# A change to a kernel

A Trainium2 kernel in raw Bass. Each change is traced through the code before it is run; then its result is given, and at the end why.

## The inputs

From the reference program:

~~~python
kernel_name = 'mk_gnn_resnorm_d4_gnn_r32_96f92c'
~~~

The reference program's inputs, by name, type and shape:

~~~text
x: float32 [50000, 128]
src: int32 [25000]
dst: int32 [25000]
edge_attr_128: float32 [25000, 128]
L0_gnn_W: float32 [128, 128]
L0_gnn_b: float32 [128]
L0_gnn_gamma: float32 [128]
L0_gnn_beta: float32 [128]
L1_gnn_weight: float32 [128, 128]
L1_gnn_bias: float32 [128]
L2_gnn_Wq: float32 [128, 128]
L2_gnn_bq: float32 [128]
L2_gnn_Wk: float32 [128, 128]
L2_gnn_bk: float32 [128]
L2_gnn_Wv: float32 [128, 128]
L2_gnn_bv: float32 [128]
L2_gnn_Wo: float32 [128, 128]
L2_gnn_bo: float32 [128]
L2_gnn_Wc: float32 [128, 8]
L2_gnn_bc: float32 [8]
L2_gnn_W1: float32 [128, 512]
L2_gnn_b1: float32 [512]
L2_gnn_W2: float32 [512, 128]
L2_gnn_b2: float32 [128]
L2_gnn_g1: float32 [128]
L2_gnn_be1: float32 [128]
L2_gnn_g2: float32 [128]
L2_gnn_be2: float32 [128]
L3_gnn_W: float32 [128, 128]
L3_gnn_b: float32 [128]
L3_gnn_alpha: float32 []
L3_gnn_gamma: float32 [128]
L3_gnn_beta: float32 [128]
~~~

## The kernel

This version passes the check below. Parts that the changes do not touch are left out, as marked.

~~~python
from contextlib import ExitStack
import concourse.bass as bass
from concourse import mybir
F32 = mybir.dt.float32
BF16 = mybir.dt.bfloat16
FP16 = mybir.dt.float16
I32 = mybir.dt.int32
ALU = mybir.AluOpType
ACT = mybir.ActivationFunctionType
AX = mybir.AxisListType
P = 128
D = 128
N = 50000
E = 25000
NH = 8
HD = D // NH
T = 200
EP = T * P
SC = 4
RE = P - 2
ET = T * RE
TB = 100
GT = 4
EG = T // GT
NJ = 8
NG = N // (P * NJ)
TAILP = (N - NG * P * NJ) // NJ
NCOL = (NG + 1) * NJ
PAD_ID = (NG + 1) * P * NJ - 1
EPS = 1e-5
BIG = 1.0e30
FAR = 1 << 20
def after(n, k=1):
    return n * k + k
class Ctx:
    def __init__(self, nc, stack):
        self.nc, self.stack = nc, stack
        self.sems = []
        self.dram = {}
    def sb(self, stack, name, shape, dt=F32):
        return stack.enter_context(self.nc.sbuf_tensor(name, shape, dt))
    def ps(self, stack, name, shape, dt=F32):
        return stack.enter_context(self.nc.psum_tensor(name, shape, dt))
    def sem(self, stack, name):
        return stack.enter_context(self.nc.semaphore(name))
def clear_semaphores(nc, sems):
    with nc.Block() as block:
        @block.gpsimd
        def _(pool):
            for s in sems:
                pool.sem_clear(s)
def fill(k, eng, table, rows, filled):
    for n in range(NG + 1):
        eng.dma_start(node_rows(table, n, tail(n)), rows[0:tail(n), :, :]).then_inc(filled, 16)
# ... lines 55 to 57 left out
        rows = k.sb(st, "ids_rows_i", [TB, 2, 2, P], I32)
        rows_f = k.sb(st, "ids_rows_f", [TB, 2, 2, P])
        low = k.sb(st, "ids_low_i", [TB, 2, 2, P], I32)
# ... lines 61 to 66 left out
        loaded = k.sem(st, "ids_loaded")
        step = k.sem(st, "ids_step")
        turned = k.sem(st, "ids_turned")
# ... lines 70 to 110 left out
            def _(pe):
                pe.wait_ge(step, 3)
                for a in range(2):
                    for b in range(2):
                        nc.tensor.transpose(pt[:, a, 0, b * TB:(b + 1) * TB], rows_f[:, a, b, :], k.ident[0:TB, 0:TB])
                        last = nc.tensor.transpose(pt[:, a, 1, b * TB:(b + 1) * TB], low_f[:, a, b, :],
                                                   k.ident[0:TB, 0:TB])
                last.then_inc(turned, 1)
# ... lines 119 to 127 left out
        step = k.sem(st, "cst_step")
        with nc.Block() as block:
            @block.gpsimd
            def _(pool):
                nc.gpsimd.iota(it[:, :], pattern=[[1, P]], base=0, channel_multiplier=0).then_inc(made, 1)
                nc.gpsimd.iota(ih[:, :], pattern=[[1, NCOL]], base=0, channel_multiplier=0).then_inc(made, 1)
                nc.gpsimd.iota(ip[:, :], pattern=[[0, 1]], base=0, channel_multiplier=1).then_inc(made, 1)
# ... lines 135 to 163 left out
        scan = k.sb(st, "cnt_scan", [P, NCOL])
        count = k.sb(st, "cnt_count", [P, NCOL])
# ... lines 166 to 170 left out
        whole = k.sb(st, "cnt_whole", [P, NCOL])
# ... lines 172 to 174 left out
        step = k.sem(st, "cnt_step")
# ... lines 176 to 180 left out
            def _(sp):
                for table in (k.agg, k.x3):
                    fill(k, sp, table, k.zeros[:, :].rearrange("p (j d) -> p j d", j=NJ), filled)
                sp.wait_ge(filled, 32 * (NG + 1))
# ... lines 185 to 223 left out
            def _(act):
                act.wait_ge(step, 3)
                nc.scalar.activation(root[:, :], k.degree[:, :], ACT.Sqrt).then_inc(rooted, 1)
# ... lines 227 to 268 left out
        turned = k.ps(st, "rank_turned", [P, 4, P])
# ... lines 270 to 460 left out
        cols = k.sb(st, tag + "_cols", [P, 4, T])
        same = k.sb(st, tag + "_same", [P, T])
        pt = k.ps(st, tag + "_pt", [P, 4, 512])
        s = {x: k.sem(st, f"{tag}_{x}") for x in ("loaded", "stored", "step", "turned", "shifted")}
# ... lines 465 to 486 left out
                        nc.vector.tensor_copy(row3[:, :, c, :], row4[:, :, :, c]).then_inc(s["step"], 1)
                    dve.wait_ge(s["turned"], 1)
                    for c in range(3):
                        nc.vector.tensor_copy(cols[:, c, :], pt[:, c, 0:T]).then_inc(s["step"], 1)
                    dve.wait_ge(s["step"], 7)
                    nc.vector.tensor_copy(order.id_col[:, :], cols[:, 0, :]).then_inc(s["step"], 1)
                    nc.vector.tensor_copy(order.eid[:, :], cols[:, 2, :]).then_inc(s["step"], 1)
# ... lines 494 to 496 left out
                nc.vector.tensor_copy(cols[:, 3, :], pt[:, 3, 0:T]).then_inc(s["step"], 1)
# ... lines 498 to 509 left out
                nc.vector.tensor_copy(order.last_idx[:, :], cols[:, 3, :]).then_inc(s["step"], 1)
# ... lines 511 to 520 left out
                    pe.sem_inc(s["turned"], 1)
# ... lines 522 to 526 left out
SS = 3
def segment_sum_phase(k, order, table, width, index, dest, tag, weigh, project=None, bias=None,
                      beside=None):
# ... lines 530 to 532 left out
        rows = k.sb(st, tag + "_rows", [P, SS, GT, width])
# ... lines 534 to 549 left out
        got, put = k.gathered, k.scattered
# ... lines 551 to 557 left out
        sems = list(s.values())
# ... lines 559 to 712 left out
    def __init__(self, id_row, id_col, prev_col, last_idx, payload=None, eid=None):
        self.id_row, self.id_col, self.prev_col, self.last_idx = id_row, id_col, prev_col, last_idx
        self.payload, self.eid = payload, eid
class Chain:
    def __init__(self, eng, sem, steps):
        self.eng, self.sem, self.steps = eng, sem, steps
    def begin(self, n):
        self.n, self.count = n, 0
    def link(self, ins):
        self.count += 1
        ins.then_inc(self.sem, 1)
        self.eng.wait_ge(self.sem, self.n * self.steps + self.count)
# ... lines 725 to 744 left out
def node_rows(table, n, p, width=D):
    at = slice(n * P * NJ, n * P * NJ + p * NJ) if isinstance(n, int) else bass.ds(n * (P * NJ), P * NJ)
    return table[at, :].rearrange("(p j) d -> p j d", p=p)
def tail(n):
    return P if n < NG else TAILP
class Linear:
    def __init__(self, k, st, tag, weight, bias=None, cols=NJ, out=None, spare=None):
        self.k, self.weight, self.bias, self.cols = k, weight, bias, cols
        banks = cols // 4
        self.turned_ps = spare or [k.ps(st, f"{tag}_tps{b}", [P, 4, P]) for b in range(banks)]
        self.out = out or [k.ps(st, f"{tag}_out{b}", [P, 4, D]) for b in range(banks)]
        self.turned_sb = k.sb(st, f"{tag}_tsb", [P, cols, P])
        self.turned = k.sem(st, tag + "_turned")
        self.copied = k.sem(st, tag + "_copied")
        self.made = k.sem(st, tag + "_made")
        self.free = k.sem(st, tag + "_free")
        self.sems = [self.turned, self.copied, self.made, self.free]
# ... lines 762 to 789 left out
    def __init__(self, k, st, tag, cols=NJ, eps=EPS, factor=1.0, slots=2, floor=None):
        self.k, self.cols, self.eps, self.factor, self.floor = k, cols, eps, factor, floor
        self.stats = k.sb(st, tag + "_stats", [P, slots, cols, 6])
        self.mean, self.gap, self.var, self.root, self.scale, self.shift = (
            k.sb(st, f"{tag}_{x}", [P, slots, cols]) for x in ("mean", "gap", "var", "root", "scale", "shift"))
        self.bias = k.sb(st, tag + "_bias", [P, 1])
# ... lines 796 to 798 left out
        self.shifted = k.sem(st, tag + "_shifted")
        self.steps = k.sem(st, tag + "_steps")
        self.set = k.sem(st, tag + "_set")
        self.sems = [self.seen, self.rooted, self.scaled, self.shifted, self.steps, self.set]
# ... lines 803 to 823 left out
    def square_root(self, act, n, u, p):
        act.wait_ge(self.seen, n + 1)
        act.wait_ge(self.set, 1)
        if self.floor is not None:
            self.k.nc.scalar.activation(self.root[0:p, u, :], self.var[0:p, u, :], ACT.Sqrt).then_inc(self.rooted, 1)
            return
        self.k.nc.scalar.activation(self.root[0:p, u, :], self.var[0:p, u, :], ACT.Sqrt, bias=self.bias[0:p, 0:1],
                                    scale=self.factor / D).then_inc(self.rooted, 1)
# ... lines 832 to 853 left out
        def keep(name, shape, dt=F32):
# ... lines 855 to 865 left out
        def passing(name, shape, dt=F32):
# ... lines 867 to 872 left out
        self.ps = k.ps(inner, "pre_ps", [P, 512])
        self.w_ps = k.ps(inner, "pre_w_ps", [P, 512])
        self.loaded, self.step, self.made, self.exp = (k.sem(inner, "pre_" + x) for x in ("loaded", "step", "made", "exp"))
        self.sems = [self.loaded, self.step, self.made, self.exp]
# ... lines 877 to 898 left out
    def tensor(self, n):
        k, pe = self.k, self.k.nc.tensor
        if n == 14:
            pe.wait_ge(self.loaded, self.all_in)
            pe.matmul(self.ps[0:3, 0:3 * D], self.be1[:, :], self.w[:, :, :].rearrange("p i d -> p (i d)"), start=True,
                      stop=True)
            pe.transpose(self.w_ps[:, 0:D], self.mean_w[:, :], k.ident[:, :]).then_inc(self.made, 1)
    def scalar(self):
        self.k.nc.scalar.wait_ge(self.loaded, self.all_in)
        self.k.nc.scalar.activation(self.k.mean_mix[:, 1:2], self.k.mean_mix[:, 0:1], ACT.Exp, scale=-1.0)\
            .then_inc(self.exp, 1)
# ... lines 910 to 1001 left out
            def _(pool):
                send_payloads(k, pool, s["used"])
# ... lines 1004 to 1055 left out
            def _(act):
                ready.scalar()
                act.wait_ge(s["pstep"], 4)
                nc.scalar.activation(work[:, 0, :], vb[:, 0:D], ACT.Sqrt, bias=k.eps[:, 0:1]).then_inc(s["astep"], 1)
# ... lines 1060 to 1085 left out
def split_biases(k, st, tag, biases, parts=None):
# ... lines 1087 to 1091 left out
        step = k.sem(inner, tag + "_step")
# ... lines 1093 to 1118 left out
CS = 4
# ... lines 1120 to 1143 left out
        norm = Norm(k, st, "cap_norm", eps=EPS / 4, slots=CS)
# ... lines 1145 to 1148 left out
        own = k.sb(st, "cap_own", [P, SC, GT, D])
# ... lines 1150 to 1342 left out
    def __init__(self, k, st):
        self.id_col = k.sb(st, "w_id", [P, T])
        self.own, self.far, self.last = (k.sb(st, "w_" + x, [P, T], I32) for x in ("own", "far", "last"))
# ... lines 1346 to 1351 left out
        cols = k.sb(st, "wo_cols", [P, 3, T])
# ... lines 1353 to 1356 left out
        ends = k.sb(st, "wo_ends", [P, 2, T])
# ... lines 1358 to 1366 left out
            def _(sp):
                for rows, first in ((row4, 0), (next4, 1)):
                    sp.dma_start(rows[:, :, :, :], k.sorted4[first:first + ET, :]
                                 .rearrange("(b r e) c -> r b e c", b=2, e=RE)).then_inc(s["loaded"], 16)
# ... lines 1371 to 1386 left out
                v.tensor_copy(row3[:, :, 2, 0:RE], next4[:, :, :, 0]).then_inc(s["rows"], 1)
# ... lines 1388 to 1439 left out
RT = 2 * GT
RU = T // RT
RF = 3
# ... lines 1443 to 1447 left out
def routing_phase(k, wide, steps):
    nc = k.nc
    with ExitStack() as st:
        def sb(name, shape, dt=F32):
            return k.sb(st, "ro_" + name, shape, dt)
        mask = sb("mask", [P, RF, RT, RE])
        far = sb("far", [P, RF, RT, D])
        both = sb("both", [P, RF, RT, D])
# ... lines 1456 to 1458 left out
        dots, logs, inv, score, weight = (sb(x, [P, 2, RT * NH]) for x in ("dots", "logs", "inv", "score", "weight"))
# ... lines 1460 to 1464 left out
        end_ps = k.ps(st, "ro_end", [P, RT, D])
# ... lines 1466 to 1473 left out
        sems = list(s.values())
# ... lines 1475 to 1481 left out
        own, sent = y, far
# ... lines 1483 to 1499 left out
        with nc.Block() as block:
# ... lines 1501 to 1587 left out
                def values(step):
                    def stage(n):
                        g, u = (step - 1) * RU + n, ((step - 1) * RU + n) % RF
                        pool.wait_ge(s[f"both_in{u}"], nth(g))
                        pool.wait_ge(s["weighed"], RU + g + 1)
                        pool.wait_ge(s["summed"], g + 1)
                        nc.gpsimd.tensor_tensor(by_head(k.vals[real, n * RT:(n + 1) * RT, :]),
                                                by_head(both[real, u, :, :]), per_head(weight[real, n % 2, :], RE),
                                                ALU.mult).then_inc(s["valued"], 1)
                    return stage
# ... lines 1598 to 1612 left out
            def _(dve):
# ... lines 1614 to 1616 left out
                def first_scores(n):
# ... lines 1618 to 1627 left out
                    ids = wide.id_col[:, n * RT:(n + 1) * RT].unsqueeze(2).broadcast_to([P, RT, RE])
# ... lines 1629 to 1651 left out
                def project(step):
# ... lines 1653 to 1686 left out
            def _(act):
                nc.scalar.preload_act_table_set("natural_log_exp_and_others")
                def first_weights(n):
# ... lines 1690 to 1693 left out
                    nc.scalar.activation(weight[:, w, :], dots[:, w, :], ACT.Exp).then_inc(s["weighed"], 1)
                def copy_ends(step):
                    def stage(n):
# ... lines 1697 to 1699 left out
                        nc.scalar.activation(end_out[:, :, :], end_ps[0:2, :, :], ACT.Copy).then_inc(s["end_copied"], 1)
# ... lines 1701 to 1707 left out
                def squares(step):
                    def stage(n):
# ... lines 1710 to 1715 left out
                        nc.scalar.activation(y[real, w, :, :], acc[w][real, :, :], ACT.Copy).then_inc(s["copied"], 1)
# ... lines 1717 to 1735 left out
                def weigh(step):
                    def stage(n):
# ... lines 1738 to 1740 left out
                        nc.scalar.activation(weight[real, w, :], score[real, w, :], ACT.Exp).then_inc(s["weighed"], 1)
# ... lines 1742 to 1790 left out
        clear_semaphores(nc, sems)
CH = 16
CT = 13
CE = CT * P
CW = T // CT
# ... lines 1796 to 1802 stand in the diff
        rows = k.sb(st, "sc_rows", [P, SC, C, 2 * D])
        attr = k.sb(st, "sc_attr", [P, 2, GT, D])
        xin = k.sb(st, "sc_xin", [P, 2, C, D])
# ... lines 1806 to 1811 left out
        dots = k.sb(st, "sc_dots", [P, GT, NH])
        norm = Norm(k, st, "sc_norm", cols=C, eps=EPS * EPS, factor=1.0 + EPS)
        t_ps = [k.ps(st, f"sc_t{b}", [P, GT, P]) for b in range(3)]
        out_ps = [k.ps(st, f"sc_o{b}", [P, GT, D]) for b in range(3)]
        attr_ps = k.ps(st, "sc_attr_ps", [P, 512])
# ... lines 1817 to 1822 stand in the diff
        full = E // (GT * P)
        assert full % 2 == 0 and full + 2 == EG
        def run(*stages):
            pipeline(EG, *((lambda g, f=f: f(g, g // 2, g % 2, P), lag) for f, lag in stages))
        with nc.Block() as block:
            @block.sync
            def _(sp):
                edge_attr = k.a["edge_attr_128"]
                def load(g, i, u, p):
                    sp.wait_ge(s["attr_free"], g + 1)
                    if not isinstance(g, int) or g < full:
                        at = slice(g * (GT * P), (g + 1) * (GT * P)) if isinstance(g, int) else bass.ds(g * (GT * P), GT * P)
                        sp.dma_start(attr[:, u, :, :], edge_attr[at, :].rearrange("(t p) d -> p t d", p=P))\
                          .then_inc(s[f"attr{u}"], 16)
                    elif g == full:
                        at, left = full * GT * P, E - full * GT * P
# ... lines 1839 to 1843 left out
                    else:
                        sp.sem_inc(s[f"attr{u}"], 16)
                def put(g, i, u, p):
                    sp.wait_ge(s["value"], g + 2)
                    at = slice(g * (GT * P), (g + 1) * (GT * P)) if isinstance(g, int) else bass.ds(g * (GT * P), GT * P)
                    sp.dma_start(k.values[at, 0:D].rearrange("(t p) d -> p t d", p=P), value[:, u, :, :])\
                      .then_inc(s[f"value_put{u}"], 16)
# ... lines 1851 to 1857 stand in the diff
            def _(pool):
                for g in range(EG):
# ... lines 1860 to 1869 left out
            def _(dve):
# ... lines 1871 to 1873 left out
                dve.sem_inc(s["scored"], 1)
# ... lines 1875 to 1881 left out
                def normalise(g, i, u, p):
                    norm.normalise(dve, g, u, P, xn[:, u, :, :], xin[:, u, :, :]).then_inc(s["normed"], 1)
                def score(g, i, u, p):
# ... lines 1885 to 1888 left out
                    nc.vector.tensor_reduce(dots[:, :, :], terms[:, :, :].rearrange("p t (h d) -> p t h d", h=NH),
                                            AX.X, ALU.add).then_inc(s["dots"], 1)
                    dve.wait_ge(s["dots"], g + 1)
                    nc.vector.tensor_tensor(k.scores[:, slice(g * GT, g * GT + GT) if isinstance(g, int) else bass.ds(g * GT, GT), :],
# ... lines 1893 to 1899 stand in the diff
                    act.wait_ge(s["turned"], g + 1)
                    act.wait_ge(s["made"], g + 1)
                    for b in range(2):
                        nc.scalar.activation(x_t[:, b * GT:(b + 1) * GT, :], t_ps[b][:, :, :], ACT.Copy)
                    nc.scalar.activation(attr_t[:, :, :], t_ps[2][:, :, :], ACT.Copy).then_inc(s["copied"], 1)
                def values(g, i, u, p):
                    act.wait_ge(s["made"], g + 2)
                    act.wait_ge(s["scored"], g + 1)
                    nc.scalar.activation(query[:, :, :], out_ps[0][:, :, :], ACT.Copy).then_inc(s["query"], 1)
                    act.wait_ge(s[f"value_put{u}"], i * 16 + 16)
# ... lines 1910 to 1916 stand in the diff
                pe.sem_inc(s["attr_free"], 2)
                def turn(g, i, u, p):
                    pe.wait_ge(s["normed"], g + 1)
                    pe.wait_ge(s["copied"], g + 1)
                    pe.wait_ge(s[f"attr{u}"], i * 16 + 16)
                    for j in range(C):
                        nc.tensor.transpose(t_ps[j // GT][:, j % GT, :], xn[:, u, j, :], k.ident[:, :])
# ... lines 1924 to 1927 left out
                    pe.sem_inc(s["attr_free"], 1)
                def project(g, i, u, p):
                    pe.wait_ge(s["copied"], g + 2)
# ... lines 1931 to 1937 left out
                    add_bias(attr_ps[:, 0:GT * NH], k.bc_parts)
                    for j in range(GT):
                        mm = nc.tensor.matmul(attr_ps[:, j * NH:(j + 1) * NH], attr_t[:, j, :], k.wc[:, :],
                                              start=False, stop=j == GT - 1, skip_group_check=True)
                    mm.then_inc(s["made"], 1)
# ... lines 1943 to 2119 stand in the diff
        self.k = k
        def sb(name, shape):
            return k.sb(st, "si_" + name, shape)
        self.b2 = k.b2
        self.both = sb("both", [P, 2, NJ, 2 * D])
        self.xin, self.x2, self.rest = (sb(x, [P, 2, NJ, D]) for x in ("xin", "x2", "rest"))
        self.norm = Norm(k, st, "si_norm")
        names = ["ready0", "ready1", "added", "x2_made", "rest_made", "x2_put0", "x2_put1", "rest_put0", "rest_put1"]
        self.s = {x: k.sem(st, "si_" + x) for x in names}
        self.sems = list(self.s.values()) + self.norm.sems
# ... lines 2130 to 2133 left out
    def load(self, n):
        s, sp, u = self.s, self.k.nc.sync, n % 2
# ... lines 2136 to 2139 left out
        sp.dma_start(self.both[0:tail(n), u, :, :], node_rows(self.k.layer1, n, tail(n), 2 * D))\
          .then_inc(s[f"ready{u}"], 16)
    def store(self, n):
        s, sp, u = self.s, self.k.nc.sync, n % 2
# ... lines 2144 to 2146 left out
        sp.dma_start(node_rows(self.k.x2, n, tail(n)), self.x2[0:tail(n), u, :, :]).then_inc(s[f"x2_put{u}"], 16)
        sp.wait_ge(s["rest_made"], n + 1)
        sp.dma_start(node_rows(self.k.rest, n, tail(n)), self.rest[0:tail(n), u, :, :]).then_inc(s[f"rest_put{u}"], 16)
    def close_sync(self, sp):
        for what in ("x2_put", "rest_put"):
            sp.wait_ge(self.s[what + "0"], 16 * (NG // 2 + 1))
            sp.wait_ge(self.s[what + "1"], 16 * (NG // 2))
    def open_vector(self, dve):
        self.norm.prepare(dve)
    def add(self, n):
# ... lines 2157 to 2159 left out
        dve.wait_ge(s[f"ready{u}"], n // 2 * 16 + 16)
# ... lines 2161 to 2184 left out
    def normalise(self, n):
# ... lines 2186 to 2191 left out
        self.norm.normalise_on_act(act, n, u, p, self.x2[:, u, :, :], self.xin[:, u, :, :]).then_inc(s["x2_made"], 1)
    def open_tensor(self, pe):
        pass
TL = 3
XS = 4
def transformer_phase(k, by_src):
# ... lines 2198 to 2200 left out
    with ExitStack() as st:
        def sb(name, shape):
            return k.sb(st, "tf_" + name, shape)
        w1, w2, b1, g2, be2 = k.w1, k.w2, k.b1, k.g2, k.be2
        x2, msum, rest = (sb(x, [P, TL, NJ, D]) for x in ("x2", "msum", "rest"))
# ... lines 2206 to 2230 left out
        with nc.Block() as block:
            @block.sync
            def _(sp):
                def load(n):
# ... lines 2235 to 2248 left out
                sp.dma_start(last_id[:, :], by_src.id_row[0:EP].rearrange("(r g e) -> r g e", r=1, e=GT * P)[:, :, GT * P - 1],
                             allow_slow_non_contiguous=True).then_inc(s["last_in"], 16)
# ... lines 2251 to 2276 left out
            def _(dve):
# ... lines 2278 to 2290 left out
                def first(n):
# ... lines 2292 to 2383 left out
        clear_semaphores(nc, [x for norm in norms for x in norm.sems] + list(s.values()))
class OwnPart:
    def __init__(self, k, st):
        nc, a = k.nc, k.a
        self.k = k
        def sb(name, shape):
            return k.sb(st, "op_" + name, shape)
        self.w_t, self.bias, self.beta = k.mean_wt, k.mean_bias, k.mean_beta
        self.gamma, self.mix, self.floor = k.mean_gamma, k.mean_mix, k.mean_floor
        self.x3, self.part, self.own, self.shifted = (sb(x, [P, 2, NJ, D]) for x in ("x3", "part", "own", "shifted"))
# ... lines 2394 to 2399 left out
        self.sems = list(self.s.values()) + self.conv.sems
# ... lines 2401 to 2405 left out
        s, sp, u = self.s, self.k.nc.sync, n % 2
# ... lines 2407 to 2414 left out
        s, sp, u = self.s, self.k.nc.sync, n % 2
# ... lines 2416 to 2422 left out
    def close_sync(self, sp):
        for what in ("own_put", "shift_put"):
            sp.wait_ge(self.s[what + "0"], 16 * (NG // 2 + 1))
            sp.wait_ge(self.s[what + "1"], 16 * (NG // 2))
# ... lines 2427 to 2475 left out
ML = 3
def mean_layer_phase(k, own_part, out):
    nc = k.nc
    with ExitStack() as st:
        def sb(name, shape):
            return k.sb(st, "ml_" + name, shape)
        agg, own, shifted = (sb(x, [P, ML, NJ, D]) for x in ("agg", "own", "shifted"))
# ... lines 2483 to 2490 left out
        with nc.Block() as block:
            @block.sync
            def _(sp):
                def load(tile, table, what, free):
# ... lines 2495 to 2546 left out
            def _(act):
                act.sem_inc(conv.copied, 1)
                def normalise(n):
# ... lines 2550 to 2563 left out
            def _(pe):
                pe.sem_inc(conv.made, 1)
                def turn(n):
                    pe.wait_ge(s[f"agg_in{n % ML}"], nth(n))
                    conv.turn(pe, n, tail(n), agg[:, n % ML, :, :])
                pipeline(NG + 1, (turn, 0), (lambda n: conv.product(pe, n, tail(n)), 0))
        clear_semaphores(nc, [x for norm in norms for x in norm.sems] + conv.sems + list(s.values()))
ROUTING_STEPS = 4
def build(nc, a, out):
# ... lines 2573 to 2575 left out
    with ExitStack() as st:
# ... lines 2577 to 2581 left out
        k.dst_row = nc.dram_tensor("dst_row", (EP + 1,), F32, kind="Internal").ap()
        k.sorted4 = nc.dram_tensor("sorted4", (EP, 4), I32, kind="Internal").ap()
        k.sorted_row = nc.dram_tensor("sorted_row", (EP + 1,), F32, kind="Internal").ap()
        k.agg = nc.dram_tensor("agg", (N, D), F32, kind="Internal").ap()
# ... lines 2586 to 2589 left out
        k.far = nc.dram_tensor("far", (RU, P, RT * D), F32, kind="Internal").ap()
        k.both = nc.dram_tensor("both", (RU, P, RT * D), F32, kind="Internal").ap()
        k.values = nc.dram_tensor("values", (EP, D + NH), F32, kind="Internal").ap()
        k.msum = nc.dram_tensor("msum", (N, D), F32, kind="Internal").ap()
# ... lines 2594 to 2596 left out
        k.own = nc.dram_tensor("own", (N, D), F32, kind="Internal").ap()
        k.shifted = nc.dram_tensor("shifted", (N, D), F32, kind="Internal").ap()
        k.x2 = nc.dram_tensor("x2", (N, D), F32, kind="Internal").ap()
        k.rest = nc.dram_tensor("rest", (N, D), F32, kind="Internal").ap()
# ... lines 2601 to 2607 left out
        k.zeros = k.sb(st, "zeros", [P, NJ * D])
# ... lines 2609 to 2612 left out
        k.ident = k.sb(st, "ident", [P, P])
# ... lines 2614 to 2620 left out
        by_dst = Order(k.dst_row, k.id_col[:, 0, 1, :], k.sb(st, "d_prev", [P, T]), k.sb(st, "d_last", [P, T], I32))
        by_src = Order(k.sorted_row, k.sb(st, "s_id", [P, T]), k.sb(st, "s_prev", [P, T]),
                       k.sb(st, "s_last", [P, T], I32), k.sorted4, k.sb(st, "s_eid", [P, T], I32))
        ready = Prepared(k, st)
# ... lines 2625 to 2627 left out
        k.before = k.sb(early, "before", [P, P])
        k.earlier = k.sb(early, "earlier", [P, P])
# ... lines 2630 to 2647 left out
        with ExitStack() as routing:
            k.end_mask = k.sb(routing, "end_mask", [P, T, 2])
            k.handed = k.sb(routing, "handed", [TB, 2, 2, T])
            wide = Wide(k, routing)
            wide_order_phase(k, wide)
            capsules_phase(k, wide)
# ... lines 2654 to 2661 stand in the diff
                rows[:, :, D:D + NH].unsqueeze(3).broadcast_to([P, GT, NH, HD]), ALU.mult)
        with ExitStack() as second:
            second_input = SecondInput(k, second)
            segment_sum_phase(k, by_src, k.values, D + NH, by_src.eid, k.msum, "msg", by_head, k.wo[:, :],
# ... lines 2666 to 2668 left out
        with ExitStack() as meaning:
# ... lines 2670 to 2690 left out
~~~

## The check

Each version is built for the chip and then run in the instruction-level simulator with its race detector on. The run must end, and the outputs must be finite and agree with the reference within bounds. A version can fail by a data race, a semaphore race, a deadlock, NaN or inf, wrong values, a read of memory that it has not written, or a refusal by the build. The simulator fills memory that was never written with NaN and refuses most reads of bytes that still belong to an earlier tile.

## Change 1, to the kernel above

~~~diff
--- before.py
+++ after.py
@@ -1796,7 +1796,7 @@
 CR = T - CW * CT
 assert CW == CH - 1
 Q = NH * CH
-def scores_phase(k, o):
+def scores_phase(k, o, ends):
     nc = k.nc
     C = 2 * GT
     with ExitStack() as st:
@@ -1817,6 +1817,7 @@
         names = ["attr0", "attr1", "attr_tail", "attr_free", "added", "normed", "turned", "copied",
                  "made", "query", "value", "value_put0", "value_put1", "product", "dots", "scored", "cleared"]
         s = {x: k.sem(st, "sc_" + x) for x in names}
+        ends.begin(st)
         in0 = list(k.gather_base)
         for u in range(SC):
             k.gather_base[u] += (EG + SC - 1 - u) // SC * 32 * GT
@@ -1851,7 +1852,8 @@
                 sp.wait_ge(s["cleared"], 1)
                 for u in range(2):
                     sp.sem_inc(s[f"value_put{u}"], 16)
-                run((load, 0), (put, 3))
+                run((load, 0), (put, 3), (lambda g, i, u, p: ends.sync(g), 0))
+                ends.close_sync()
                 for u in range(2):
                     sp.wait_ge(s[f"value_put{u}"], 16 * (EG // 2) + 16)
             @block.gpsimd
@@ -1893,7 +1895,7 @@
                                             dots[:, :, :],
                                             attr_ps[:, 0:GT * NH].rearrange("p (t h) -> p t h", h=NH),
                                             ALU.add).then_inc(s["scored"], 1)
-                run((normalise, 1), (score, 2), (add, 0))
+                run((normalise, 1), (score, 2), (add, 0), (lambda g, i, u, p: ends.vector(g), 0))
             @block.scalar
             def _(act):
                 def copy(g, i, u, p):
@@ -1910,7 +1912,8 @@
                     nc.scalar.activation(value[:, u, :, :], out_ps[2][:, :, :], ACT.Copy).then_inc(s["value"], 1)
                 act.sem_inc(s["copied"], 1)
                 act.sem_inc(s["value"], 1)
-                run((values, 2), (copy, 1), (lambda g, i, u, p: norm.square_root(act, g, u, p), 0))
+                run((values, 2), (copy, 1), (lambda g, i, u, p: norm.square_root(act, g, u, p), 0),
+                    (lambda g, i, u, p: ends.scalar(g), 0))
             @block.tensor
             def _(pe):
                 pe.sem_inc(s["made"], 1)
@@ -1943,177 +1946,218 @@
                 def add_bias(out, parts):
                     nc.tensor.matmul(out, k.ones_bias[:, :], parts[:, :, :].rearrange("r t d -> r (t d)"), start=True,
                                      stop=False, skip_group_check=True)
-                run((turn, 1), (project, 1))
-        clear_semaphores(nc, norm.sems + list(s.values()))
-def softmax_phase(k, o):
+                run((turn, 1), (project, 1), (lambda g, i, u, p: ends.tensor(g), 0))
+        clear_semaphores(nc, norm.sems + list(s.values()) + ends.sems)
+class EdgeEnds:
+    def __init__(self, k, st, o):
+        def sb(name, shape):
+            return k.sb(st, "ee_" + name, shape)
+        self.k, self.o = k, o
+        self.ids, self.flags = sb("ids", [Q, CE + 2]), sb("flags", [Q, 6])
+        self.keep, self.gate, self.edge, self.far = (sb(x, [Q, 2, CE]) for x in ("keep", "gate", "edge", "far"))
+        self.row, self.row_far = sb("row", [1, 4, Q]), sb("row_far", [1, 4, Q])
+        self.low = sb("low", [Q, 1])
+    def begin(self, st):
+        k = self.k
+        self.bo_rows = k.sb(st, "ee_bo_rows", [P, NJ, D])
+        self.row_ps = k.ps(st, "ee_row_ps", [P, 4, Q])
+        self.s = {x: k.sem(st, "ee_" + x) for x in ("set", "loaded", "kept", "flagged", "rows", "placed", "edged", "bo_in",
+                                                    "msum_filled")}
+        self.sems = list(self.s.values())
+    def sync(self, n):
+        k, s, o, ids = self.k, self.s, self.o, self.ids
+        sp = k.nc.sync
+        if n < NJ:
+            sp.dma_start(self.bo_rows[:, n, :], k.a["L2_gnn_bo"].partition_broadcast(P)).then_inc(s["bo_in"], 16)
+        if 2 <= n < 2 + NH:
+            if n == 2:
+                sp.wait_ge(s["set"], 1)
+            q = (n - 2) * CH
+            whole = o.id_row[0:CW * CE].rearrange("(c e) -> c e", c=CW)
+            sp.dma_start(ids[q:q + CW, 1:CE + 1], whole).then_inc(s["loaded"], 16)
+            sp.dma_start(ids[q + CW:q + CH, 1:CR * P + 1], o.id_row[CW * CE:EP].rearrange("(c e) -> c e", c=1))\
+              .then_inc(s["loaded"], 16)
+            sp.dma_start(ids[q:q + CW, CE + 1:CE + 2], o.id_row[1:CW * CE + 1].rearrange("(c e) -> c e", c=CW)
+                         [:, CE - 1:CE], allow_slow_non_contiguous=True).then_inc(s["loaded"], 16)
+            sp.dma_start(ids[q + 1:q + CH, 0:1], whole[:, CE - 1:CE], allow_slow_non_contiguous=True)\
+              .then_inc(s["loaded"], 16)
+        if n == 12:
+            sp.wait_ge(s["bo_in"], 16 * NJ)
+        for b in (2 * (n - 12), 2 * (n - 12) + 1):
+            if 0 <= b <= NG:
+                sp.dma_start(node_rows(k.msum, b, tail(b)), self.bo_rows[0:tail(b), :, :]).then_inc(s["msum_filled"], 16)
+    def close_sync(self):
+        self.k.nc.sync.wait_ge(self.s["msum_filled"], 16 * (NG + 1))
+    def vector(self, n):
+        s, v, ids, keep, flags, row = self.s, self.k.nc.vector, self.ids, self.keep, self.flags, self.row
+        own = ids[:, 1:CE + 1]
+        if n == 0:
+            v.memset(self.low[:, :], -BIG)
+            v.memset(ids[:, :], -7.0).then_inc(s["set"], 1)
+        if n == 14:
+            v.wait_ge(s["loaded"], 16 * 4 * NH)
+            v.tensor_tensor(keep[:, 0, :], own, ids[:, 0:CE], ALU.is_equal).then_inc(s["kept"], 1)
+            v.tensor_tensor(flags[:, 2:3], ids[:, 1:2], ids[:, CE:CE + 1], ALU.is_equal).then_inc(s["flagged"], 1)
+        if n == 15:
+            v.tensor_tensor(keep[:, 1, :], own, ids[:, 2:CE + 2], ALU.is_equal).then_inc(s["kept"], 1)
+            v.wait_ge(s["kept"], 2)
+            v.tensor_copy(flags[:, 0:1], keep[:, 0, 0:1]).then_inc(s["flagged"], 1)
+            v.tensor_copy(flags[:, 1:2], keep[:, 1, CE - 1:CE]).then_inc(s["flagged"], 1)
+            v.wait_ge(s["flagged"], 3)
+            v.tensor_tensor(flags[:, 3:4], flags[:, 0:1], flags[:, 2:3], ALU.mult).then_inc(s["flagged"], 1)
+            v.tensor_tensor(flags[:, 4:5], flags[:, 1:2], flags[:, 2:3], ALU.mult).then_inc(s["flagged"], 1)
+            v.wait_ge(s["flagged"], 5)
+            v.memset(keep[:, 0, 0:1], 0.0).then_inc(s["kept"], 1)
+            v.memset(keep[:, 1, CE - 1:CE], 0.0).then_inc(s["kept"], 1)
+        if n == 18:
+            v.wait_ge(s["rows"], 1)
+            v.tensor_copy(row[:, :, :], self.row_ps[0:1, :, :]).then_inc(s["placed"], 1)
+            v.wait_ge(s["placed"], 1)
+            heads = row[:, :, :].rearrange("p a (h c) -> p a h c", c=CH)
+            v.memset(heads[:, 0, :, 0], 0.0).then_inc(s["placed"], 1)
+            v.memset(heads[:, 1, :, CH - 1], 0.0).then_inc(s["placed"], 1)
+            v.memset(heads[:, 2, :, 0], 0.0).then_inc(s["placed"], 1)
+            v.memset(heads[:, 3, :, CH - 1], 0.0).then_inc(s["placed"], 1)
+            v.wait_ge(s["placed"], 5)
+            v.tensor_scalar(self.row_far[:, :, :], row[:, :, :], BIG, -BIG, ALU.mult, ALU.add)
+        if n in (20, 22):
+            d = (n - 20) // 2
+            v.tensor_scalar(self.edge[:, d, :], own, ids[:, (CE if d else 1):(CE + 1 if d else 2)], None,
+                            ALU.is_equal).then_inc(s["edged"], 1)
+    def scalar(self, n):
+        s, act = self.s, self.k.nc.scalar
+        if n in (24, 26):
+            d = (n - 24) // 2
+            act.wait_ge(s["kept"], 4)
+            act.activation(self.gate[:, d, :], self.keep[:, d, :], ACT.Identity, bias=self.low[:, 0:1], scale=BIG)
+        if n in (28, 30):
+            d = (n - 28) // 2
+            act.wait_ge(s["edged"], d + 1)
+            act.activation(self.far[:, d, :], self.edge[:, d, :], ACT.Identity, bias=self.low[:, 0:1], scale=BIG)
+    def tensor(self, n):
+        if n == 16:
+            self.k.nc.tensor.wait_ge(self.s["flagged"], 5)
+            for a, f in enumerate((0, 1, 3, 4)):
+                ins = self.k.nc.tensor.transpose(self.row_ps[0:1, a, :], self.flags[:, f:f + 1], self.k.ident[0:Q, 0:Q])
+            ins.then_inc(self.s["rows"], 1)
+PARTS = ((0, 3), (3, 6), (6, 9), (9, CT))
+def softmax_phase(k, ends):
     nc = k.nc
     with ExitStack() as st:
         def sb(name, shape, dt=F32):
             return k.sb(st, "sm_" + name, shape, dt)
-        bo_rows = sb("bo_rows", [P, NJ, D])
         packed = sb("packed", [P, CT, Q])
-        ids = sb("ids", [Q, CE + 2])
-        keep = sb("keep", [Q, 2, CE])
-        gate = sb("gate", [Q, CE])
-        edge = sb("edge", [Q, CE])
         score = sb("score", [Q, CE])
         p = sb("p", [Q, CE])
         run = sb("run", [Q, 2, CE])
-        flags = sb("flags", [Q, 6])
-        row = sb("row", [1, 6, Q])
-        line = sb("line", [1, 4, Q])
-        col = sb("col", [Q, 2])
+        line = sb("line", [1, 2, 2, Q])
+        handed = sb("handed", [1, 2, Q])
+        col = sb("col", [Q, 2, 2])
+        warm = sb("warm", [Q, 1])
         t_ps = k.ps(st, "sm_t_ps", [P, 4, P])
-        row_ps = k.ps(st, "sm_row_ps", [P, 4, Q])
-        end_ps = k.ps(st, "sm_end_ps", [P, 512])
+        end_ps = k.ps(st, "sm_end_ps", [P, 4, Q])
         col_ps = k.ps(st, "sm_col_ps", [P, 512])
         back_ps = k.ps(st, "sm_back_ps", [P, 4, Q])
-        s = {x: k.sem(st, "sm_" + x) for x in ("loaded", "set", "step", "packed", "turned", "copied", "rows", "ends",
-                                               "cols", "exp", "back", "unpacked", "put", "bo_loaded", "msum_filled")}
+        s = {x: k.sem(st, "sm_" + x) for x in ("packed", "turned", "copied", "step", "swept", "ended", "handed", "turned_back",
+                                               "exp", "shifted", "probs", "back", "unpacked", "put")}
+        keep, gate, edge, far, row, row_far = ends.keep, ends.gate, ends.edge, ends.far, ends.row, ends.row_far
+        tiles = k.scores[:, 0:CW * CT, :].rearrange("p (c k) h -> p k h c", c=CW)
         with nc.Block() as block:
             @block.sync
             def _(sp):
-                sp.wait_ge(s["set"], 1)
-                for h in range(NH):
-                    q = h * CH
-                    whole = o.id_row[0:CW * CE].rearrange("(c e) -> c e", c=CW)
-                    sp.dma_start(ids[q:q + CW, 1:CE + 1], whole).then_inc(s["loaded"], 16)
-                    sp.dma_start(ids[q + CW:q + CH, 1:CR * P + 1], o.id_row[CW * CE:EP].rearrange("(c e) -> c e", c=1))\
-                      .then_inc(s["loaded"], 16)
-                    sp.dma_start(ids[q:q + CW, CE + 1:CE + 2], o.id_row[1:CW * CE + 1].rearrange("(c e) -> c e", c=CW)
-                                 [:, CE - 1:CE], allow_slow_non_contiguous=True).then_inc(s["loaded"], 16)
-                    sp.dma_start(ids[q + 1:q + CH, 0:1], whole[:, CE - 1:CE], allow_slow_non_contiguous=True)\
-                      .then_inc(s["loaded"], 16)
-                sp.wait_ge(s["unpacked"], 1)
-                sp.dma_start(k.values[:, D:D + NH].rearrange("(t p) h -> p t h", p=P), k.scores[:, :, :])\
-                  .then_inc(s["put"], 16)
-                sp.wait_ge(s["put"], 16)
-                sp.wait_ge(s["msum_filled"], 16 * (NG + 1))
+                for kt in range(CT):
+                    sp.wait_ge(s["unpacked"], kt + 1)
+                    sp.dma_start(k.values[0:CW * CE, D:D + NH].rearrange("(c k p) h -> p k c h", k=CT, p=P)[:, kt, :, :],
+                                 k.scores[:, 0:CW * CT, :].rearrange("p (c k) h -> p k c h", k=CT)[:, kt, :, :])\
+                      .then_inc(s["put"], 16)
+                    if kt == CR:
+                        sp.dma_start(k.values[CW * CE:EP, D:D + NH].rearrange("(k p) h -> p k h", p=P),
+                                     k.scores[:, CW * CT:T, :]).then_inc(s["put"], 16)
+                sp.wait_ge(s["put"], 16 * (CT + 1))
             @block.vector
             def _(dve):
                 v = nc.vector
                 c = Chain(dve, s["step"], 0)
                 c.begin(0)
-                v.memset(ids[:, :], -7.0).then_inc(s["set"], 1)
                 chunks = packed[:, :, :].rearrange("p k (h c) -> p k h c", c=CH)
                 v.memset(chunks[:, CR:CT, :, CW], 0.0)
                 for ch in range(CH):
                     wide = CT if ch < CW else CR
                     ins = v.tensor_copy(chunks[:, 0:wide, :, ch], k.scores[:, ch * CT:ch * CT + wide, :])
                 ins.then_inc(s["packed"], 1)
+                c.link(v.memset(handed[:, :, :], -BIG))
                 for kt in range(CT):
                     dve.wait_ge(s["turned"], kt + 1)
                     v.tensor_copy(score[:, kt * P:(kt + 1) * P], t_ps[0:Q, kt % 4, :]).then_inc(s["copied"], 1)
                 dve.wait_ge(s["copied"], CT)
-                dve.wait_ge(s["loaded"], 16 * 4 * NH)
-                own = ids[:, 1:CE + 1]
-                v.tensor_tensor(keep[:, 0, :], own, ids[:, 0:CE], ALU.is_equal)
-                c.link(v.tensor_tensor(keep[:, 1, :], own, ids[:, 2:CE + 2], ALU.is_equal))
-                v.tensor_copy(flags[:, 0:1], keep[:, 0, 0:1])
-                v.tensor_copy(flags[:, 1:2], keep[:, 1, CE - 1:CE])
-                c.link(v.tensor_tensor(flags[:, 2:3], ids[:, 1:2], ids[:, CE:CE + 1], ALU.is_equal))
-                v.tensor_tensor(flags[:, 3:4], flags[:, 0:1], flags[:, 2:3], ALU.mult)
-                c.link(v.tensor_tensor(flags[:, 4:5], flags[:, 1:2], flags[:, 2:3], ALU.mult))
-                v.memset(keep[:, 0, 0:1], 0.0)
-                c.link(v.memset(keep[:, 1, CE - 1:CE], 0.0))
-                dve.wait_ge(s["rows"], 1)
-                c.link(v.tensor_copy(row[:, 0:4, :], row_ps[0:1, :, :]))
-                heads = row[:, 0:4, :].rearrange("p a (h c) -> p a h c", c=CH)
-                v.memset(heads[:, 0, :, 0], 0.0)
-                v.memset(heads[:, 1, :, CH - 1], 0.0)
-                v.memset(heads[:, 2, :, 0], 0.0)
-                c.link(v.memset(heads[:, 3, :, CH - 1], 0.0))
-                def scan(d, data, additive, out):
-                    def way(ap):
+                def both_ways(turn, data, gates, rows, first, ops):
+                    def way(ap, d):
                         return ap[:, ::-1] if d else ap
-                    c.link(v.tensor_scalar(edge[:, :], own, ids[:, (CE if d else 1):(CE + 1 if d else 2)], None,
-                                           ALU.is_equal))
-                    if additive:
-                        c.link(v.tensor_copy(line[:, 0:2, :], row[:, (1 if d else 0):4:2, :]))
-                        c.link(v.tensor_tensor_scan(way(out), way(keep[:, d, :]), way(data), 0.0, ALU.mult, ALU.add))
-                    else:
-                        c.link(v.tensor_scalar(edge[:, :], edge[:, :], BIG, -BIG, ALU.mult, ALU.add))
-                        c.link(v.tensor_scalar(gate[:, :], keep[:, d, :], BIG, -BIG, ALU.mult, ALU.add))
-                        c.link(v.tensor_scalar(line[:, 0:2, :], row[:, (1 if d else 0):4:2, :], BIG, -BIG, ALU.mult,
-                                               ALU.add))
-                        c.link(v.tensor_tensor_scan(way(out), way(gate[:, :]), way(data), -BIG, ALU.add, ALU.max))
-                    scan.count += 1
-                    c.link(v.tensor_copy(col[:, 0:1], out[:, 0:1] if d else out[:, CE - 1:CE]))
-                    scan.ready.append(c.count)
-                    dve.wait_ge(s["ends"], scan.count)
-                    c.link(v.tensor_copy(line[:, 2, :], end_ps[0:1, 0:Q]))
-                    ops = (ALU.mult, ALU.add) if additive else (ALU.add, ALU.max)
-                    c.link(v.tensor_tensor_scan(way(line[:, 3, :]), way(line[:, 1, :]), way(line[:, 2, :]),
-                                                0.0 if additive else -BIG, *ops))
-                    c.link(v.memset(line[:, 2, :], 0.0))
-                    shift = (line[:, 2, 0:Q - 1], line[:, 3, 1:Q], line[:, 0, 0:Q - 1]) if d else \
-                        (line[:, 2, 1:Q], line[:, 3, 0:Q - 1], line[:, 0, 1:Q])
-                    if not additive:
-                        c.link(v.memset(line[:, 2, :], -BIG))
-                    c.link(v.tensor_tensor(*shift, ops[0]))
-                    scan.lines.append(c.count)
-                    dve.wait_ge(s["cols"], scan.count)
-                    c.link(v.tensor_copy(col[:, 1:2], col_ps[0:Q, 0:1]))
-                    if additive:
-                        c.link(v.scalar_tensor_tensor(out, edge[:, :], col[:, 1:2], out, ALU.mult, ALU.add))
-                    else:
-                        c.link(v.scalar_tensor_tensor(out, edge[:, :], col[:, 1:2], out, ALU.add, ALU.max))
-                scan.count, scan.ready, scan.lines = 0, [], []
-                scan(0, score[:, :], False, run[:, 0, :])
-                scan(1, score[:, :], False, run[:, 1, :])
+                    for d in range(2):
+                        c.link(v.tensor_tensor_scan(way(run[:, d, :], d), way(gates[:, d, :], d), way(data, d), first, *ops))
+                        v.tensor_copy(col[:, d, 0:1], run[:, d, 0:1] if d else run[:, d, CE - 1:CE]).then_inc(s["swept"], 1)
+                    for d in range(2):
+                        dve.wait_ge(s["ended"], 2 * turn + d + 1)
+                        c.link(v.tensor_copy(line[:, d, 0, :], end_ps[0:1, d, :]))
+                        c.link(v.tensor_tensor_scan(way(line[:, d, 1, :], d), way(rows[:, 2 + d, :], d),
+                                                    way(line[:, d, 0, :], d), first, *ops))
+                        shift = (handed[:, 1, 0:Q - 1], line[:, 1, 1, 1:Q], rows[:, 1, 0:Q - 1]) if d else \
+                            (handed[:, 0, 1:Q], line[:, 0, 1, 0:Q - 1], rows[:, 0, 1:Q])
+                        v.tensor_tensor(*shift, ops[0]).then_inc(s["handed"], 1)
+                    for d in range(2):
+                        dve.wait_ge(s["turned_back"], 2 * turn + d + 1)
+                        c.link(v.tensor_copy(col[:, d, 1:2], col_ps[0:Q, d:d + 1]))
+                both_ways(0, score[:, :], gate, row_far, -BIG, (ALU.add, ALU.max))
+                for d in range(2):
+                    ins = v.scalar_tensor_tensor(run[:, d, :], far[:, d, :], col[:, d, 1:2], run[:, d, :], ALU.add, ALU.max)
+                c.link(v.memset(handed[:, :, :], 0.0))
                 c.link(v.tensor_tensor(run[:, 0, :], run[:, 0, :], run[:, 1, :], ALU.max))
-                c.link(v.tensor_tensor(score[:, :], score[:, :], run[:, 0, :], ALU.subtract))
-                softmax_phase.shifted = c.count
+                v.tensor_tensor(score[:, :], score[:, :], run[:, 0, :], ALU.subtract).then_inc(s["shifted"], 1)
                 dve.wait_ge(s["exp"], 1)
-                scan(0, p[:, :], True, run[:, 0, :])
-                scan(1, p[:, :], True, run[:, 1, :])
-                c.link(v.tensor_tensor(run[:, 0, :], run[:, 0, :], run[:, 1, :], ALU.add))
-                c.link(v.tensor_tensor(run[:, 0, :], run[:, 0, :], p[:, :], ALU.subtract))
-                c.link(v.reciprocal(run[:, 1, :], run[:, 0, :]))
-                c.link(v.tensor_tensor(p[:, :], p[:, :], run[:, 1, :], ALU.mult))
-                softmax_phase.probs = c.count
-                softmax_phase.ready, softmax_phase.lines = scan.ready, scan.lines
-                scores = k.scores[:, 0:CW * CT, :].rearrange("p (c k) h -> p k h c", c=CW)
+                both_ways(1, p[:, :], keep, row, 0.0, (ALU.mult, ALU.add))
+                for d in range(2):
+                    ins = v.scalar_tensor_tensor(run[:, d, :], edge[:, d, :], col[:, d, 1:2], run[:, d, :], ALU.mult, ALU.add)
+                c.link(ins)
+                for a, b in PARTS:
+                    at = slice(a * P, b * P)
+                    c.link(v.tensor_tensor(run[:, 0, at], run[:, 0, at], run[:, 1, at], ALU.add))
+                    c.link(v.tensor_tensor(run[:, 0, at], run[:, 0, at], p[:, at], ALU.subtract))
+                    c.link(v.reciprocal(run[:, 1, at], run[:, 0, at]))
+                    v.tensor_tensor(p[:, at], p[:, at], run[:, 1, at], ALU.mult).then_inc(s["probs"], 1)
+            @block.scalar
+            def _(act):
+                nc.scalar.activation(warm[:, :], k.zeros[0:Q, 0:1], ACT.Exp)
+                act.wait_ge(s["shifted"], 1)
+                nc.scalar.activation(p[:, :], score[:, :], ACT.Exp).then_inc(s["exp"], 1)
                 for kt in range(CT):
-                    dve.wait_ge(s["back"], kt + 1)
+                    act.wait_ge(s["back"], kt + 1)
                     back = back_ps[:, kt % 4, :].rearrange("p (h c) -> p h c", c=CH)
                     if kt < CR:
-                        v.tensor_copy(k.scores[:, CW * CT + kt, :], back[:, :, CW])
-                    ins = v.tensor_copy(scores[:, kt, :, :], back[:, :, 0:CW])
-                    ins.then_inc(s["copied"], 1)
-                dve.wait_ge(s["copied"], 2 * CT)
-                dve.sem_inc(s["unpacked"], 1)
-            @block.scalar
-            def _(act):
-                for j in range(NJ):
-                    act.dma_start(bo_rows[:, j, :], k.a["L2_gnn_bo"].partition_broadcast(P)).then_inc(s["bo_loaded"], 16)
-                act.wait_ge(s["bo_loaded"], 16 * NJ)
-                fill(k, act, k.msum, bo_rows, s["msum_filled"])
-                act.wait_ge(s["step"], softmax_phase.shifted)
-                nc.scalar.activation(p[:, :], score[:, :], ACT.Exp).then_inc(s["exp"], 1)
+                        nc.scalar.activation(k.scores[:, CW * CT + kt, :], back[:, :, CW], ACT.Copy)
+                    nc.scalar.activation(tiles[:, kt, :, :], back[:, :, 0:CW], ACT.Copy).then_inc(s["unpacked"], 1)
             @block.tensor
             def _(pe):
                 pe.wait_ge(s["packed"], 1)
                 for kt in range(CT):
-                    if kt >= 1:
-                        pe.wait_ge(s["copied"], kt)
+                    if kt >= 4:
+                        pe.wait_ge(s["copied"], kt - 3)
                     nc.tensor.transpose(t_ps[0:Q, kt % 4, :], packed[:, kt, :], k.ident[:, :])\
                         .then_inc(s["turned"], 1)
-                pe.wait_ge(s["step"], 3)
-                for a, f in enumerate((0, 1, 3, 4)):
-                    ins = nc.tensor.transpose(row_ps[0:1, a, :], flags[:, f:f + 1], k.ident[0:Q, 0:Q])
-                ins.then_inc(s["rows"], 1)
-                for n in range(4):
-                    pe.wait_ge(s["step"], softmax_phase.ready[n])
-                    nc.tensor.transpose(end_ps[0:1, 0:Q], col[:, 0:1], k.ident[0:Q, 0:Q]).then_inc(s["ends"], 1)
-                    pe.wait_ge(s["step"], softmax_phase.lines[n])
-                    nc.tensor.transpose(col_ps[0:Q, 0:1], line[:, 2, :], k.ident[0:1, 0:1]).then_inc(s["cols"], 1)
-                pe.wait_ge(s["step"], softmax_phase.probs)
-                for kt in range(CT):
-                    if kt >= 1:
-                        pe.wait_ge(s["copied"], CT + kt)
-                    nc.tensor.transpose(back_ps[:, kt % 4, :], p[:, kt * P:(kt + 1) * P], k.ident[0:Q, 0:Q])\
-                        .then_inc(s["back"], 1)
+                for turn in range(2):
+                    for d in range(2):
+                        pe.wait_ge(s["swept"], 2 * turn + d + 1)
+                        nc.tensor.transpose(end_ps[0:1, d, :], col[:, d, 0:1], k.ident[0:Q, 0:Q]).then_inc(s["ended"], 1)
+                    for d in range(2):
+                        pe.wait_ge(s["handed"], 2 * turn + d + 1)
+                        nc.tensor.transpose(col_ps[0:Q, d:d + 1], handed[:, d, :], k.ident[0:1, 0:1])\
+                            .then_inc(s["turned_back"], 1)
+                for m, (a, b) in enumerate(PARTS):
+                    pe.wait_ge(s["probs"], m + 1)
+                    for kt in range(a, b):
+                        if kt >= 4:
+                            pe.wait_ge(s["unpacked"], kt - 3)
+                        nc.tensor.transpose(back_ps[:, kt % 4, :], p[:, kt * P:(kt + 1) * P], k.ident[0:Q, 0:Q])\
+                            .then_inc(s["back"], 1)
         clear_semaphores(nc, list(s.values()))
 class SecondInput:
     def __init__(self, k, st):
@@ -2654,8 +2698,10 @@
             k.vals = k.sb(routing, "vals", [P, T, D])
             routing_phase(k, wide, ROUTING_STEPS)
         k.scores = k.sb(st, "scores", [P, T, NH])
-        scores_phase(k, by_dst)
-        softmax_phase(k, by_dst)
+        with ExitStack() as scoring:
+            ends = EdgeEnds(k, scoring, by_dst)
+            scores_phase(k, by_dst, ends)
+            softmax_phase(k, ends)
         def by_head(dve, out, rows, g):
             return nc.vector.tensor_tensor(
                 out.rearrange("p t (h d) -> p t h d", h=NH), rows[:, :, 0:D].rearrange("p t (h d) -> p t h d", h=NH),
~~~

### Trace

1. The hunks, in order.
- `scores_phase` gains `ends`. `ends.begin(st)` adds SBUF `bo_rows`, one PSUM tensor `row_ps` and nine semaphores.
- Sync, vector, scalar and tensor each run an `ends` stage at lag 0, and sync then calls `close_sync`. The final clear also covers `ends.sems`.
- `EdgeEnds` moves the id loads, `keep`, `flags`, `row`, `gate`, `edge` and `far` and the msum fill out of softmax.
- `softmax_phase` is rewritten. It has `t_ps`, `end_ps`, `col_ps` and `back_ps`, runs the two directions side by side, moves unpacking to the scalar engine, and stores the scores in 14 DMAs.
- `build` wraps both phases in a `scoring` stack.

2. PSUM room in scores. `t_ps` takes 3 banks, `out_ps` 3, `attr_ps` 1, and `row_ps` [P,4,128] in fp32 is 2048 bytes, so 1 more. The total is 8 of 8, which fits. In softmax the four tensors are 4·128·4 = 2048 or 512·4 = 2048 bytes each, one bank apiece.

3. Does the id load complete with the right count? Sync at n=2 waits `set` 1, given by the DVE memset at n=0. For n=2..9 it issues 4 DMAs each, 32 in all, or 512. DVE at n=14 waits `16 * 4 * NH` = 512, the full total. Cells not loaded (column 0 of each q row, and the end of row q+15) keep -7.0. This part is sound.

4. msum fill. `bo_rows` receives 8 DMAs at n=0..7, and n=12 waits 128. NG = 50000//1024 = 48, so b runs 0..48, the last at n=36. `close_sync` waits 16·49, which matches. EG = 50, so n=36 is reached.

5. Flags and row.
- At n=15 DVE waits `kept` 2, copies flags 0 and 1, waits `flagged` 3, multiplies, waits `flagged` 5, then memsets the keep borders, bringing `kept` to 4.
- PE at n=16 waits `flagged` 5 and writes only `row_ps`. DVE at n=18 waits `rows` 1 before reading. Only one write group ever touches that bank, so no collision arises there.
- The scalar engine at n=24 and 26 waits `kept` 4 before reading `keep`. `low` is written ahead of `set` on the same queue. At n=28 and 30 it waits `edged` 1 and 2, issued at n=20 and 22.
- Nothing waits backwards, so there is no deadlock.

6. Softmax forward transposes. PE runs `if kt >= 4: pe.wait_ge(s["copied"], kt - 3)` and writes `t_ps[0:Q, kt % 4, :]`. DVE runs `dve.wait_ge(s["turned"], kt + 1)` and reads `t_ps[0:Q, kt % 4, :]`.
- kt=0: PE writes columns 0..127 and `turned` becomes 1. DVE starts its read of slot 0.
- kt=1: PE has no wait and writes slot 1, columns 128..255, while DVE may still be reading slot 0.
- kt=4: PE waits `copied` 1 and then writes slot 0, while DVE may be reading slot 1.
- kt=12: PE waits `copied` 9, so DVE may be reading slot 9, 10 or 11 modulo 4.

Do the slots lie in different banks? Step 2 gives 2048 bytes for the whole tensor, so all four slots are one bank, and all use partitions 0..127. The bytes are disjoint, so there is no overwrite of live data. The bank is shared though. The Trainium skill's PSUM page states that a TensorE write and a VectorE read on one bank and quadrant at once raise PSUM_COLLISION, disjoint columns included. The removed form, `if kt >= 1: pe.wait_ge(s["copied"], kt)`, ordered every write after the previous copy. No remaining line orders transpose 1 against copy 0.

7. Ends. PE writes `end_ps[0:1, 1, :]` after `swept` 2. DVE, after issuing the swept-2 copy, waits only `ended` 1, already met by the d=0 transpose, and reads `end_ps[0:1, 0, :]`. The write of d=1 begins at the same moment in the same bank and quadrant, with no order between them. `col_ps` has the same shape: both `handed` steps are signalled before DVE's first `turned_back` wait, so PE may be writing column 1 while DVE reads column 0.

8. Back. PE waits `unpacked` kt-3 only from kt=4, while the scalar engine reads `back_ps[:, kt % 4, ...]`. After `back` 1, PE writes slot 1 while ACT reads slot 0. One bank again, so a third engine pair is exposed.

9. Data dependencies in the rest. `handed` is memset to -BIG and linked before use. It is reset to 0.0 after `turned_back` 2 has been waited, so PE has read it. `run`, `line` and `col` are chained through `c.link` or `swept`. The second `scalar_tensor_tensor` pair ends in `c.link(ins)`. `p` is written by ACT after `shifted` and read after `exp`.

10. Unpack and stores. ACT increments `unpacked` on the last copy for each kt, and the in-order queue puts the tail copy before it. At kt=CR, with CR = 200 - 195 = 5, all five tail columns (kt 0..4) are written before the tail DMA. `put` gets 13+1 increments, and the wait is 16·14. Every DMA here has at most two dims beside the partition. This closes on the printed counts.

11. Weighing. Values agree with the removed version. The fault met first is the forward transpose loop, where PE's write for kt=1 and DVE's read for kt=0 share the `t_ps` bank with nothing between them. The same pattern recurs in `end_ps`, `col_ps` and `back_ps`. The forecast is a PSUM bank conflict reported as a data race, with some doubt left about how strictly disjoint columns are checked.

Verdict before the run: it fails with a data race (chance of passing: 14 in 100).

### Result

The version failed with a data race.

~~~text
PsumBankConflict: PSUM bank conflict (core 0): DVE READ(sm_t_ps) and the earlier PE WRITE(sm_t_ps) both use PSUM bank 0, partitions 0-31, and nothing orders them: the earlier instruction is PE instruction #7038 and engine DVE is only synchronized with PE instructions through #7035.
Prior Instruction I-35529 :  PE Matmult out=[dt.float32@sm_t_ps_set+384:[[512, 128], [1, 128]]] in=[dt.float32@ident_set:[[128, 128], [1, 128]], dt.float32@sm_packed_set+384:[[1664, 128], [1, 128]]] start_tensor_calc=True stop_tensor_calc=True is_transpose=True tile_size=(128, 128) tile_position=(0, 0)  update:S[sm_turned]++1
Current Instruction I-35374 : DVE TensorCopy wait:S[sm_turned]>=1 out=[dt.float32@sm_score_set:[[1664, 128], [1, 128]]] in=[dt.float32@sm_t_ps_set:[[512, 128], [1, 128]]]  update:S[sm_copied]++1
~~~

## Trying a fix

Step 6 found it: the message's PE write at `sm_t_ps_set+384` is transpose kt=3, unordered against DVE's slot-0 read after `sm_turned` 1. Steps 7 and 8 name the siblings. Each slot needs its own bank; `back_ps` can reuse the finished `t_ps`, giving 4+2+2 banks.

~~~diff
--- before.py
+++ after.py
@@ -2055,8 +2055,8 @@
         col = sb("col", [Q, 2, 2])
         warm = sb("warm", [Q, 1])
-        t_ps = k.ps(st, "sm_t_ps", [P, 4, P])
-        end_ps = k.ps(st, "sm_end_ps", [P, 4, Q])
-        col_ps = k.ps(st, "sm_col_ps", [P, 512])
-        back_ps = k.ps(st, "sm_back_ps", [P, 4, Q])
+        t_ps = k.ps(st, "sm_t_ps", [P, 4, 512])
+        end_ps = k.ps(st, "sm_end_ps", [P, 2, 512])
+        col_ps = k.ps(st, "sm_col_ps", [P, 2, 512])
+        back_ps = t_ps
         s = {x: k.sem(st, "sm_" + x) for x in ("packed", "turned", "copied", "step", "swept", "ended", "handed", "turned_back",
                                                "exp", "shifted", "probs", "back", "unpacked", "put")}
@@ -2089,5 +2089,5 @@
                 for kt in range(CT):
                     dve.wait_ge(s["turned"], kt + 1)
-                    v.tensor_copy(score[:, kt * P:(kt + 1) * P], t_ps[0:Q, kt % 4, :]).then_inc(s["copied"], 1)
+                    v.tensor_copy(score[:, kt * P:(kt + 1) * P], t_ps[0:Q, kt % 4, 0:P]).then_inc(s["copied"], 1)
                 dve.wait_ge(s["copied"], CT)
                 def both_ways(turn, data, gates, rows, first, ops):
@@ -2099,5 +2099,5 @@
                     for d in range(2):
                         dve.wait_ge(s["ended"], 2 * turn + d + 1)
-                        c.link(v.tensor_copy(line[:, d, 0, :], end_ps[0:1, d, :]))
+                        c.link(v.tensor_copy(line[:, d, 0, :], end_ps[0:1, d, 0:Q]))
                         c.link(v.tensor_tensor_scan(way(line[:, d, 1, :], d), way(rows[:, 2 + d, :], d),
                                                     way(line[:, d, 0, :], d), first, *ops))
@@ -2107,5 +2107,5 @@
                     for d in range(2):
                         dve.wait_ge(s["turned_back"], 2 * turn + d + 1)
-                        c.link(v.tensor_copy(col[:, d, 1:2], col_ps[0:Q, d:d + 1]))
+                        c.link(v.tensor_copy(col[:, d, 1:2], col_ps[0:Q, d, 0:1]))
                 both_ways(0, score[:, :], gate, row_far, -BIG, (ALU.add, ALU.max))
                 for d in range(2):
@@ -2132,5 +2132,5 @@
                 for kt in range(CT):
                     act.wait_ge(s["back"], kt + 1)
-                    back = back_ps[:, kt % 4, :].rearrange("p (h c) -> p h c", c=CH)
+                    back = back_ps[:, kt % 4, 0:Q].rearrange("p (h c) -> p h c", c=CH)
                     if kt < CR:
                         nc.scalar.activation(k.scores[:, CW * CT + kt, :], back[:, :, CW], ACT.Copy)
@@ -2142,13 +2142,13 @@
                     if kt >= 4:
                         pe.wait_ge(s["copied"], kt - 3)
-                    nc.tensor.transpose(t_ps[0:Q, kt % 4, :], packed[:, kt, :], k.ident[:, :])\
+                    nc.tensor.transpose(t_ps[0:Q, kt % 4, 0:P], packed[:, kt, :], k.ident[:, :])\
                         .then_inc(s["turned"], 1)
                 for turn in range(2):
                     for d in range(2):
                         pe.wait_ge(s["swept"], 2 * turn + d + 1)
-                        nc.tensor.transpose(end_ps[0:1, d, :], col[:, d, 0:1], k.ident[0:Q, 0:Q]).then_inc(s["ended"], 1)
+                        nc.tensor.transpose(end_ps[0:1, d, 0:Q], col[:, d, 0:1], k.ident[0:Q, 0:Q]).then_inc(s["ended"], 1)
                     for d in range(2):
                         pe.wait_ge(s["handed"], 2 * turn + d + 1)
-                        nc.tensor.transpose(col_ps[0:Q, d:d + 1], handed[:, d, :], k.ident[0:1, 0:1])\
+                        nc.tensor.transpose(col_ps[0:Q, d, 0:1], handed[:, d, :], k.ident[0:1, 0:1])\
                             .then_inc(s["turned_back"], 1)
                 for m, (a, b) in enumerate(PARTS):
@@ -2157,5 +2157,5 @@
                         if kt >= 4:
                             pe.wait_ge(s["unpacked"], kt - 3)
-                        nc.tensor.transpose(back_ps[:, kt % 4, :], p[:, kt * P:(kt + 1) * P], k.ident[0:Q, 0:Q])\
+                        nc.tensor.transpose(back_ps[:, kt % 4, 0:Q], p[:, kt * P:(kt + 1) * P], k.ident[0:Q, 0:Q])\
                             .then_inc(s["back"], 1)
         clear_semaphores(nc, list(s.values()))
~~~

Every slot now fills one 2048-byte bank, and the existing `kt - 3` waits cover its reuse. The first write through `back_ps` follows `probs`, which DVE signals after all `t_ps` copies. Eight banks are exactly full; `scores_phase` already fits eight under the same outer stack. The remaining risk is a hidden second fault in the scans or the strided score stores, but their links and counts close. Chance of passing: 84 in 100.

The patched version passed the check.

The run confirms that the patch clears the reported conflict and that nothing else stops the check; the patched version was not run on a chip. It cures the fault with no wait added and the lookahead kept. It gives up spare PSUM room. "the existing `kt - 3` waits cover its reuse" holds for `t_ps` and for `back_ps`, its second name, alone: `end_ps` and `col_ps` are reused behind `swept` and `handed`. No run tested the edits to `end_ps`, `col_ps` or `back_ps` alone.

## Why change 1 failed

The deciding rule is on the Trainium skill's PSUM page: two engines on one bank and quadrant at once collide, even on disjoint columns, and the reads can return wrong data. Before the change, `if kt >= 1: pe.wait_ge(s["copied"], kt)` put each write behind the previous copy. A chip would be exposed too whenever the accesses overlap in time.

The trace in hindsight. The forecast was right, by the right cause. Step 6 decided it. One remark is false: step 8 calls TensorE against ScalarE a third engine pair, but it is the second, since `t_ps`, `end_ps` and `col_ps` all expose TensorE against VectorE. The forecast does not rest on it. Step 6 took kt=1 against copy 0; the message shows a later transpose against the same copy, the same missing edge. The conflicts of steps 7 and 8, in `end_ps`, `col_ps` and `back_ps`, were not reported, because the run stopped first. In the patched version each slot has a bank to itself, and `back_ps` is `t_ps` used again after `probs`. Its pass also clears, for the simulator, the moved id loads, flags, msum fill and tail stores of steps 3, 4, 5 and 10, which the repair leaves unchanged. The doubt in step 11 about disjoint columns is settled: the checker counts the bank and partitions.

To carry over. When a wait is loosened from one-behind to slots-behind on a PSUM ring, compute each slot's bytes: slots inside one 2 KiB bank still need each engine's accesses, reads and writes alike, ordered against another engine's accesses to any slot on the same quadrant.
